# A change to a kernel

A Trainium2 kernel in Tile for eight cores. Each change is traced through the code before it is run; then its result is given, and at the end why.

## The inputs

From the reference program:

~~~python
kernel_name = 'mk_conv_preact_d1_conv_nhwc768_r2_8650c2'
_drawn_inputs = setup_float32
def setup_float32(seed: int=0):
    np.random.seed(seed)
    _w = jnp.asarray
    def _rec_inputs():
        import jax
        import jax.numpy as jnp
        _gk = jax.random.key(0)
        x = -0.0002221 + 1 * jax.random.normal(jax.random.fold_in(_gk, 1), (8, 32, 32, 384), jnp.float32)
        return x
    x = _rec_inputs()
    def _L0_conv_setup():
        import jax, jax.numpy as jnp
        import numpy as np
        DIM = 384
        NUM_BLOCKS = 4
        BLOCK = DIM // NUM_BLOCKS
        SCALE = 0.02
        def _block_mul(t, w):
            return jnp.einsum('...bd,bdk->...bk', t, w)
        key = jax.random.key(0)
        ks = jax.random.split(key, 7)
        x = jax.random.normal(ks[0], (8, 32, 32, DIM), dtype=jnp.float32)
        w1 = SCALE * jax.random.normal(ks[1], (2, NUM_BLOCKS, BLOCK, BLOCK), dtype=jnp.float32)
        b1 = SCALE * jax.random.normal(ks[2], (2, NUM_BLOCKS, BLOCK), dtype=jnp.float32)
        w2 = SCALE * jax.random.normal(ks[3], (2, NUM_BLOCKS, BLOCK, BLOCK), dtype=jnp.float32)
        b2 = SCALE * jax.random.normal(ks[4], (2, NUM_BLOCKS, BLOCK), dtype=jnp.float32)
        lim = 1.0 / np.sqrt(DIM)
        bias_w = jax.random.uniform(ks[5], (DIM, DIM), minval=-lim, maxval=lim, dtype=jnp.float32)
        bias_b = jax.random.uniform(ks[6], (DIM,), minval=-lim, maxval=lim, dtype=jnp.float32)
        return {'x': x, 'w1': w1, 'b1': b1, 'w2': w2, 'b2': b2, 'bias_w': bias_w, 'bias_b': bias_b}
    _L0_conv_all = _L0_conv_setup()
    _L0_conv_in = {k: v for k, v in _L0_conv_all.items() if k in ('w1', 'b1', 'w2', 'b2', 'bias_w', 'bias_b')}
    del _L0_conv_all
    return {'x': x, 'L0_conv_w1': _L0_conv_in['w1'], 'L0_conv_b1': _L0_conv_in['b1'], 'L0_conv_w2': _L0_conv_in['w2'], 'L0_conv_b2': _L0_conv_in['b2'], 'L0_conv_bias_w': _L0_conv_in['bias_w'], 'L0_conv_bias_b': _L0_conv_in['bias_b']}
def setup_float32(seed=0):
    import zlib
    import numpy as np
    out = dict(_drawn_inputs(seed))
    spreads = {}
    factors = {'L0_conv_b1': 8.0}
    for name, (base, spread) in spreads.items():
        noise = np.random.default_rng([zlib.crc32(name.encode()), seed]).standard_normal(out[name].shape)
        drawn = base * np.exp(spread * noise) if base else spread * noise
        out[name] = jnp.asarray(drawn.astype(out[name].dtype))
    for name, factor in factors.items():
        out[name] = (out[name] * factor).astype(out[name].dtype)
    return out
def setup_inputs():
    return {k: jnp.asarray(v).astype(jnp.bfloat16) for k, v in setup_float32(0).items()}
~~~

## The kernel

This version passes the check below.

~~~python
import numpy as np
import ml_dtypes
from concourse import mybir, bass
from concourse.libnrt import PhysicalAddress, get_dma_mask_from_physical, logical_to_physical_core_id
BF = mybir.dt.bfloat16
F32 = mybir.dt.float32
AF = mybir.ActivationFunctionType
ALU = mybir.AluOpType
def input_shard_spec():
    return {"x": (("core_a", "core_b", "hbm"), None, None, None)}
def _tables():
    th = 2 * np.pi / 32
    n = np.arange(32)
    D = np.zeros((4, 32, 16, 4, 2))
    for h4 in range(4):
        for k in range(16):
            D[h4, :, k, h4, 0] = np.cos(th * k * n)
            D[h4, :, k, h4, 1] = -np.sin(th * k * n)
        D[h4, :, 0, h4, 1] = np.cos(np.pi * n)
    D = D.reshape(128, 128)
    I = np.eye(128)
    C = np.cos(th * np.outer(n, n))
    S = np.sin(th * np.outer(n, n))
    G3 = np.zeros((2, 32, 2, 2, 2, 32))
    for k in range(2):
        G3[k, :, 0, 0, k] = C / 32
        G3[k, :, 0, 1, k] = -S / 32
        G3[k, :, 1, 0, k] = S / 32
        G3[k, :, 1, 1, k] = C / 32
    G32 = np.tile(G3[0][:, :, :, 0].reshape(32, 128), (4, 1))
    G3 = G3.reshape(2, 8, 4, 256).transpose(1, 0, 2, 3)
    G3 = np.tile(G3.reshape(64, 256), (2, 1))
    C5 = C.reshape(32, 4, 2, 4) / 32
    S5 = S.reshape(32, 4, 2, 4) / 32
    HA = np.zeros((2, 2, 32, 2, 2, 4, 2, 2, 4, 2))
    for k in range(2):
        for w in range(2):
            HA[k, w, :, k, 0, :, :, w, :, 0] = C5
            HA[k, w, :, k, 1, :, :, w, :, 0] = -S5
            HA[k, w, :, k, 0, :, :, w, :, 1] = S5
            HA[k, w, :, k, 1, :, :, w, :, 1] = C5
    H0 = HA[:, :, :, 0].copy()
    H0[0, 0, :, :, :, :, 0, :, 1] = 0
    HA = HA.reshape(128, 512)
    H0 = H0.reshape(128, 256)
    H16 = np.zeros((128, 4, 2, 2, 4, 2))
    H16[0:32, :, :, 0, :, 1] = C5
    H16[32:64, :, :, 0, :, 1] = -S5
    H16[65, :, :, 0, :, 0] = 1.0
    HB = np.zeros((128, 2, 2, 4, 2))
    HB[64, 0, :, 0, 1] = 1.0
    HB[66, 0, :, 0, 0] = 1.0
    H16[66, 0, 0, :, 0, 0] = 1.0
    H16[66, 0, 0, 0, 0, 1] = 1.0
    H16[64, 0, 0, 1, 0, 1] = 1.0
    H16 = H16.reshape(128, 128)
    HB = HB.reshape(128, 32)
    ind = np.zeros((128, 2, 8, 2, 4))
    ind[::32, :, 0, :, 0] = 32.0
    ind = ind.reshape(128, 128)
    ind16 = np.zeros((128, 32))
    ind16[::32, 0] = 32.0
    W7 = np.zeros((4, 2, 2, 4, 2, 2, 2, 4, 32))
    for p in range(8):
        for kk in range(2):
            kw = 2 * p + kk
            re = (1.0 if kw == 0 else 2.0) * np.cos(th * kw * n)
            im = np.cos(np.pi * n) if kw == 0 else -2.0 * np.sin(th * kw * n)
            for h4 in range(4):
                for e in range(2):
                    W7[p % 4, e, kk, h4, 0, p // 4, e, h4] = re
                    W7[p % 4, e, kk, h4, 1, p // 4, e, h4] = im
    W7 = W7.reshape(128, 512)
    g = np.arange(128) // 4
    A = (g[:, None] == g[None, :]) / 12288.0
    bf = lambda a: np.ascontiguousarray(a).astype(ml_dtypes.bfloat16)
    return (bf(np.concatenate([D, I], 1)),
            bf(np.concatenate([G3, G32, ind, ind16], 1)),
            bf(np.concatenate([HA, H0, H16, HB, W7], 1)), A.astype(np.float32))
def kernel(tc, ins, outs):
    nc = tc.nc
    x = ins["x"]
    out = outs[0]
    tA, tB, tC, tM = _tables()
    dA = nc.inline_tensor(tA, name="tab_a")
    dB = nc.inline_tensor(tB, name="tab_b")
    dC = nc.inline_tensor(tC, name="tab_c")
    dM = nc.inline_tensor(tM, name="tab_m")
    xv = x.rearrange("b h w c -> (b h w) c").rearrange("(t p) c -> p t c", p=128)
    ov = out.rearrange("b h w c -> (b h w) c").rearrange("(r t p) c -> r p t c", p=128, r=8)
    E = mybir.EngineType
    with tc.sbuf_pool(name="sb", bufs=1) as pool, tc.psum_pool(name="ps", bufs=2) as pp:
        def ps(tag):
            return pp.tile([128, 2, 512], F32, name="ps" + tag, tag=tag)
        xs = pool.tile([128, 8, 388], BF, name="xs")
        ta = pool.tile([128, 256], BF, name="ta")
        tb = pool.tile([128, 544], BF, name="tb")
        tcc = pool.tile([128, 1440], BF, name="tcc")
        mm = pool.tile([128, 128], F32, name="mm")
        w1r = pool.tile([128, 2, 3, 96], BF, name="w1r")
        w2i = pool.tile([128, 3, 96], BF, name="w2i")
        w2n = pool.tile([96, 2, 4, 96], BF, name="w2n")
        w4 = pool.tile([128, 2, 3, 192], BF, name="w4")
        bwn = pool.tile([128, 3, 384], BF, name="bwn")
        b1t = pool.tile([128, 2, 96], BF, name="b1t")
        b2i = pool.tile([128, 384], BF, name="b2i")
        b2c = pool.tile([96, 4], BF, name="b2c")
        eps = pool.tile([128, 1], F32, name="eps")
        scr = pool.tile([128, 2], F32, name="scr")
        wrm = pool.tile([128, 128], BF, name="wrm")
        T24 = pool.tile([128, 4, 96], BF, name="T24")
        gat = pool.tile([128, 8, 8, 384], BF, name="gat")
        osb = pool.tile([128, 8, 384], BF, name="osb")
        Dm = ta[:, 0:128]
        Id = ta[:, 128:256]
        G3 = tb[:, 0:256].rearrange("p (i n) -> p i n", i=2)
        G32 = tb[:, 256:384].rearrange("p (i n) -> p i n", i=2)
        IND = tb[:, 384:512]
        IND16 = tb[:, 512:544]
        HA = tcc[:, 0:512].rearrange("p (k i t m) -> p k i t m", k=2, i=2, t=4)
        H0 = tcc[:, 512:768].rearrange("p (i t m) -> p i t m", i=2, t=4)
        H16 = tcc[:, 768:896].rearrange("p (t m) -> p t m", t=4)
        HB = tcc[:, 896:928]
        W7 = tcc[:, 928:1440].rearrange("p (q e m) -> p q e m", q=2, e=2)
        nc.vector.memset(wrm[:], 0.0)
        nc.vector.memset(eps[:], 1e-5)
        nc.vector.memset(scr[:], 1.0)
        nc.vector.memset(xs[:, :, 384:388], 1.0)
        nc.gpsimd.memset(T24[:], 0.0)
        nc.scalar.activation(out=scr[:, 1:2], in_=scr[:, 0:1], func=AF.Sqrt)
        nc.sync.dma_start(out=ta[:], in_=dA[:, :])
        nc.scalar.dma_start(out=xs[:, 0:2, 0:384], in_=xv[:, 0:2])
        nc.sync.dma_start(out=xs[:, 2:4, 0:384], in_=xv[:, 2:4])
        nc.scalar.dma_start(out=xs[:, 4:6, 0:384], in_=xv[:, 4:6])
        nc.sync.dma_start(out=xs[:, 6:8, 0:384], in_=xv[:, 6:8])
        nc.sync.dma_start(out=w2n[:], in_=ins["L0_conv_w2"].rearrange("r b d k -> d r b k"))
        nc.sync.dma_start(out=mm[:], in_=dM[:, :])
        w1v = ins["L0_conv_w1"].rearrange("r b (i j) k -> (b i) r (j k)", j=3)
        w2v = ins["L0_conv_w2"].rearrange("r b (i j) k -> (b i) r j k", j=3)
        nc.sync.dma_start(out=w1r[:].rearrange("p r j k -> p r (j k)"), in_=w1v)
        nc.sync.dma_start(out=bwn[:], in_=ins["L0_conv_bias_w"].rearrange("(s p) c -> p s c", p=128))
        b2 = ins["L0_conv_b2"]
        nc.sync.dma_start(out=b2c[:], in_=b2[0].rearrange("b k -> k b"))
        T24f = T24[:].rearrange("p b k -> p (b k)")
        nc.sync.dma_start(out=b2i[64:65, :], in_=b2[1:2].rearrange("r b k -> r (b k)"))
        nc.sync.dma_start(out=T24f[66:67], in_=b2[0:1].rearrange("r b k -> r (b k)"))
        nc.sync.dma_start(out=tb[:], in_=dB[:, :])
        nc.sync.dma_start(out=b1t[0:128:32, :, :], in_=ins["L0_conv_b1"].rearrange("r b k -> b r k"))
        nc.sync.dma_start(out=w2i[:], in_=w2v[:, 1])
        nc.sync.dma_start(out=w4[:, 0, :, 0:96], in_=w2v[:, 0])
        nc.sync.dma_start(out=T24f[65:66],
                          in_=ins["L0_conv_bias_b"].rearrange("(o c) -> o c", o=1))
        nc.sync.dma_start(out=tcc[:], in_=dC[:, :])
        Y = pool.tile([128, 3, 1024], BF, name="Y")
        Yz = pool.tile([128, 3, 128], BF, name="Yz")
        Y16 = pool.tile([128, 3, 32], BF, name="Y16")
        Yr = Y[:].rearrange("p j (a g w h r) -> p j a g w h r", a=8, g=8, w=2, h=4)
        YW = Y[:].rearrange("p j (a g e) -> p (j a) g e", a=8, g=8)
        w1s = pool.tile([128, 2, 3, 192], BF, name="w1s")
        w2T = pool.tile([96, 2, 4, 96], BF, name="w2T")
        bwT = pool.tile([128, 3, 384], BF, name="bwT")
        bwS = pool.tile([128, 3, 384], BF, name="bwS")
        P = [pool.tile([128, 2, 2, 4, 96], BF, name=f"P{g}") for g in range(2)]
        P4 = pool.tile([128, 2, 96], BF, name="P4")
        R = [pool.tile([128, 3, 2, 4, 32], BF, name=f"R{t}") for t in range(4)]
        R4 = pool.tile([128, 3, 2, 32], BF, name="R4")
        T2 = [pool.tile([128, 2, 2, 4, 96], BF, name=f"T2{g}") for g in range(2)]
        U = [pool.tile([128, 2, 384], BF, name=f"U{t}") for t in range(4)]
        st = pool.tile([128, 2], F32, name="st")
        junk = pool.tile([128, 128], F32, name="junk")
        nm = pool.tile([128, 1], F32, name="nm")
        nm32 = pool.tile([128, 1], F32, name="nm32")
        nv = pool.tile([128, 1], F32, name="nv")
        sd = pool.tile([128, 1], F32, name="sd")
        rs = pool.tile([128, 1], F32, name="rs")
        mms = nc.tensor.matmul
        v, s = nc.vector, nc.scalar
        TT = [(1, 2), (3, 0)]
        with tc.manual_schedule(engines={E.PE, E.Activation, E.DVE}):
            gram = ps("b")
            for i in range(24):
                mms(gram[:, 1, 0:128], wrm[:], wrm[:], start=True, stop=True)
            for t2 in range(4):
                pt = ps("aaba"[t2])
                for tt in range(2):
                    t = 2 * t2 + tt
                    for j in range(3):
                        lw = xs[:, t, j:j + 382:3]
                        mms(pt[:, tt, j * 128:(j + 1) * 128], lw, Dm, start=True, stop=True)
                        mms(gram[:, 0, 0:129], lw, xs[:, t, j:j + 385:3], start=(t == 0 and j == 0), stop=(t == 7 and j == 2))
                for tt in range(2):
                    t = 2 * t2 + tt
                    src = pt[:, tt, 0:384].rearrange("p (a e) -> p a e", e=16)
                    dst = YW[:, :, t]
                    if tt == 0:
                        s.copy(out=dst, in_=src)
                    else:
                        v.tensor_copy(out=dst, in_=src)
            pw = ps("b")
            for r in range(2):
                for b in range(4):
                    mms(pw[0:96, r, b * 96:(b + 1) * 96], w2n[:, r, b], Id[0:96, 0:96], start=True, stop=True)
            s.mul(out=st[:, 0:1], in_=gram[:, 0, 128:129], mul=-1.0)
            v.tensor_tensor_reduce(out=junk[:], in0=gram[:, 0, 0:128], in1=Id, scale=1.0, scalar=0.0,
                                   op0=ALU.mult, op1=ALU.add, accum_out=st[:, 1:2])
            s.copy(out=w2T[:, 0], in_=pw[0:96, 0, 0:384].rearrange("p (b k) -> p b k", b=4))
            v.tensor_copy(out=w2T[:, 1], in_=pw[0:96, 1, 0:384].rearrange("p (b k) -> p b k", b=4))
            mms(gram[:, 1, 0:2], mm[:], st[:], start=True, stop=True)
            v.tensor_scalar(out=nv[:], in0=gram[:, 1, 0:1], scalar1=gram[:, 1, 0:1], scalar2=gram[:, 1, 1:2],
                            op0=ALU.mult, op1=ALU.subtract)
            v.tensor_scalar(out=nm32[:], in0=gram[:, 1, 0:1], scalar1=32.0, scalar2=None, op0=ALU.mult)
            s.activation(out=sd[:], in_=nv[:], func=AF.Sqrt, scale=-1.0, bias=eps[:])
            v.reciprocal(out=rs[:], in_=sd[:])
            s.mul(out=w1s[:, 1, :, 96:192], in_=w1r[:, 0], mul=rs[:])
            v.tensor_scalar(out=w1s[:, 0].rearrange("p j (r k) -> p r j k", r=2), in0=w1r[:], scalar1=rs[:],
                            scalar2=None, op0=ALU.mult)
            v.tensor_scalar(out=w1s[:, 1, :, 0:96], in0=w1r[:, 1], scalar1=rs[:], scalar2=-1.0,
                            op0=ALU.mult, op1=ALU.mult)
            v.tensor_scalar(out=Yr[:, :, 0, :, 0, :, 0], in0=Yr[:, :, 0, :, 0, :, 0], scalar1=nm32[:], scalar2=None,
                            op0=ALU.add)
            nc.gpsimd.tensor_copy(out=Y16[:].rearrange("p j (g h) -> p j g h", g=8), in_=Yr[:, :, 0, :, 0, :, 1])
            nc.gpsimd.tensor_copy(out=Yz[:], in_=Y[:, :, 1:256:2])
            nc.gpsimd.memset(Yz[:].rearrange("p j (a g w h) -> p j a g w h", a=2, g=8, w=2)[:, :, 0, :, 0, :], 0.0)
            pw2 = ps("a")
            for r in range(2):
                for j in range(3):
                    for b in range(4):
                        mms(pw2[32 * b:32 * b + 32, r, j * 96:(j + 1) * 96], w2T[:, r, b, j:j + 94:3], w2n[:, 1, b],
                            start=True, stop=True)
            s.copy(out=w4[:, 0, :, 96:192], in_=pw2[:, 0, 0:288].rearrange("p (j k) -> p j k", j=3))
            nc.gpsimd.tensor_scalar(out=w4[:, 1, :, 0:96], in0=w2i[:], scalar1=-1.0, scalar2=None, op0=ALU.mult)
            v.scalar_tensor_tensor(out=w4[:, 1, :, 96:192], in0=pw2[:, 1, 0:288].rearrange("p (j k) -> p j k", j=3),
                                   scalar=-1.0, in1=w4[:, 0, :, 0:96], op0=ALU.mult, op1=ALU.add)
            def bias_weights():
                for half in range(2):
                    pb = ps("b")
                    if half == 1:
                        for b in range(4):
                            mms(pb[64:65, 1, b * 96:(b + 1) * 96], b2c[:, b:b + 1], w2n[:, 1, b], start=True, stop=True)
                    for j in ((0, 1) if half == 0 else (2,)):
                        for sc in range(3):
                            mms(pb[:, j % 2, sc * 128:(sc + 1) * 128], bwn[:, sc, j:j + 382:3], Id, start=True, stop=True)
                    if half == 0:
                        s.copy(out=bwT[:, 0:2], in_=pb[:, 0:2, 0:384])
                    else:
                        v.tensor_copy(out=bwT[:, 2], in_=pb[:, 0, 0:384])
                        v.tensor_tensor(out=T24f[64:65], in0=pb[64:65, 1, 0:384], in1=b2i[64:65], op=ALU.add)
                nc.gpsimd.tensor_scalar(out=bwS[:], in0=bwT[:], scalar1=rs[:], scalar2=1.0 / 32, op0=ALU.mult, op1=ALU.mult)
            def evac(dst, src, eng):
                if eng == 0:
                    s.copy(out=dst, in_=src)
                else:
                    v.tensor_copy(out=dst, in_=src)
            def S2(g):
                pr = [ps("ab"[g]), ps("ab"[g])]
                if g == 0:
                    for r in range(2):
                        for step in range(4):
                            for b in range(4):
                                lo, hi = 32 * b, 32 * b + 32
                                o = pr[0][lo:hi, r, 384:480]
                                if step == 0:
                                    mms(o, IND16[lo:lo + 1, :], b1t[lo:lo + 1, r], start=True, stop=False,
                                        tile_position=(lo, lo))
                                else:
                                    mms(o, Y16[lo:hi, step - 1, :], w1s[lo:hi, 0, step - 1, 96 * r:96 * r + 96],
                                        start=False, stop=(step == 3), tile_position=(lo, lo))
                for i, t in enumerate(TT[g]):
                    for step in range(7):
                        for b in range(4):
                            o = pr[b // 2][:, b % 2, 192 * i:192 * i + 192]
                            lo, hi = 32 * b, 32 * b + 32
                            if step == 0:
                                mms(o, IND[lo:lo + 1, :], b1t[lo:lo + 1].rearrange("p r k -> p (r k)"),
                                    start=True, stop=False, tile_position=(lo, 0))
                                continue
                            ri, j = (step - 1) // 3, (step - 1) % 3
                            lw = Yz[lo:hi, j] if (t == 0 and ri) else Y[lo:hi, j, 256 * t + ri:256 * t + 256:2]
                            mms(o, lw, w1s[lo:hi, ri, j], start=False, stop=(step == 6), tile_position=(lo, 0))
                for k in range(2):
                    evac(P[g][:, :, :, 2 * k:2 * k + 2].rearrange("p t r b k -> p b (t r) k"),
                         pr[k][:, :, 0:384].rearrange("p b (a k) -> p b a k", a=4), k)
                if g == 0:
                    evac(P4[:], pr[0][:, :, 384:480], 0)
            def S3(g):
                pr = [ps("ab"[g]), ps("ab"[g])]
                if g == 1:
                    for j in range(3):
                        for ri in range(2):
                            for b in range(4):
                                lo, hi = 32 * b, 32 * b + 32
                                o = pr[0][lo:hi, j // 2, 384 + 64 * (j % 2):448 + 64 * (j % 2)]
                                mms(o, P4[lo:hi, ri, j:j + 94:3],
                                    G32[lo:hi, ri],
                                    start=(ri == 0), stop=(ri == 1), tile_position=(lo, lo))
                for i in range(2):
                    for j in range(3):
                        for ri in range(2):
                            for k in range(2):
                                lo, hi = 64 * k, 64 * k + 64
                                mms(pr[i][:, k, j * 128:(j + 1) * 128],
                                    P[g][lo:hi, i, ri].rearrange("p b k -> p (b k)")[:, j:j + 382:3], G3[lo:hi, ri],
                                    start=(ri == 0), stop=(ri == 1), tile_position=(lo, 0))
                if g == 1:
                    s.activation(out=R4[:, 0:2].rearrange("p j r n -> p (j r n)"), in_=pr[0][:, 0, 384:512], func=AF.Relu)
                    s.activation(out=R4[:, 2].rearrange("p r n -> p (r n)"), in_=pr[0][:, 1, 384:448], func=AF.Relu)
                for i, t in enumerate(TT[g]):
                    src = pr[i][:, :, 0:384].rearrange("p k (a n) -> p k a n", a=6)
                    dst = R[t][:].rearrange("p j r (k w) n -> p k (j r) (w n)", k=2)
                    if i == 0:
                        s.activation(out=dst, in_=src, func=AF.Relu)
                    else:
                        v.tensor_scalar(out=dst, in0=src, scalar1=0.0, scalar2=None, op0=ALU.max)
            def S4(g):
                pr = [ps("ab"[g]), ps("ab"[g])]
                if g == 1:
                    for r in range(2):
                        for j in range(3):
                            for ri in range(2):
                                for b in range(4):
                                    lo, hi = 32 * b, 32 * b + 32
                                    mms(pr[b // 2][32 * r:32 * r + 32, b % 2, 384:480], R4[lo:hi, j, ri],
                                        w4[lo:hi, ri, j, 96 * r:96 * r + 96], start=(j == 0 and ri == 0),
                                        stop=(j == 2 and ri == 1), tile_position=(lo, 32 * r))
                for i, t in enumerate(TT[g]):
                    for j in range(3):
                        for ri in range(2):
                            for b in range(4):
                                lo, hi = 32 * b, 32 * b + 32
                                mms(pr[b // 2][:, b % 2, 192 * i:192 * i + 192], R[t][lo:hi, j, ri].rearrange("p g k -> p (g k)"),
                                    w4[lo:hi, ri, j], start=(j == 0 and ri == 0), stop=(j == 2 and ri == 1),
                                    tile_position=(lo, 0))
                if g == 1:
                    for k in range(2):
                        evac(T24[0:64, 2 * k:2 * k + 2], pr[k][0:64, :, 384:480], k)
                for k in range(2):
                    evac(T2[g][:, :, :, 2 * k:2 * k + 2].rearrange("p t r b k -> p b (t r) k"),
                         pr[k][:, :, 0:384].rearrange("p b (a k) -> p b a k", a=4), k)
            def bias(TP, q, pu):
                for j in range(3):
                    for i in range(4):
                        o = 128 * (4 * q + i) + 32 * TP
                        mms(pu[32 * i:32 * i + 32, q, 0:384], Y[:, j, o:o + 32], bwS[:, j], start=(j == 0), stop=False,
                            tile_position=(0, 32 * i))
            def S5(TP, q, pu):
                if TP == 0 or q == 0:
                    for i in range(4):
                        if q == 0 and i == 0 or TP == 0:
                            mms(pu[32 * i:32 * i + 32, q, 0:384], H16[:, TP] if q == 0 and i == 0 else HB, T24f,
                                start=False, stop=False, tile_position=(0, 32 * i))
                for ri in range(2):
                    for i in range(4):
                        p = 4 * q + i
                        t, k = p // 2, p % 2
                        g = 0 if t in TT[0] else 1
                        mms(pu[32 * i:32 * i + 32, q, 0:384], H0[:, ri, TP] if p == 0 else HA[:, k, ri, TP],
                            T2[g][:, TT[g].index(t), ri].rearrange("p b k -> p (b k)"),
                            start=False, stop=(ri == 1), tile_position=(0, 32 * i))
                evac(U[TP][:, q], pu[:, q, 0:384], q)
            def S7(TP):
                po = ps("b")
                for e in range(2):
                    for q in range(2):
                        mms(po[:, e, 0:384], W7[:, q, e], U[TP][:, q], start=(q == 0), stop=(q == 1))
                for e in range(2):
                    v.tensor_tensor(out=osb[:, 2 * TP + e], in0=po[:, e, 0:384], in1=xs[:, 2 * TP + e, 0:384], op=ALU.add)
            bias_weights()
            S2(0)
            S2(1)
            S3(0)
            S3(1)
            S4(0)
            S4(1)
            pu = [ps("a")]
            bias(0, 0, pu[0])
            bias(0, 1, pu[0])
            S5(0, 0, pu[0])
            S5(0, 1, pu[0])
            for TP in range(4):
                if TP < 3:
                    pu.append(ps("a"))
                    bias(TP + 1, 0, pu[TP + 1])
                S7(TP)
                if TP < 3:
                    bias(TP + 1, 1, pu[TP + 1])
                    S5(TP + 1, 0, pu[TP + 1])
                    S5(TP + 1, 1, pu[TP + 1])
        with tc.collective(replica_groups=[list(range(8))], shared_outs=[gat[:]], sems=8) as cc:
            for arm in tc.SwitchCoreId([E.Pool, E.SP]):
                rank = arm.logical % 8
                node = arm.node_id_4
                phys = lambda lg: logical_to_physical_core_id(lg, node, trn_type="TRN2")
                root = phys(arm.logical - rank)
                if rank:
                    dst = PhysicalAddress.from_phys(root, node_id=node)
                    mask = get_dma_mask_from_physical(arm.pa.phys, root)
                    for T in range(8):
                        cc.remote_dma(gat[:, T, rank], osb[:, T], remote_sem=cc.sems[T],
                                      pid=dst.pnc, routing_id=dst.rid, dma_engine_mask=mask)
                else:
                    cc.wait_entry_barrier(synchronizes=[gat[:]])
                    inc = sum(bin(get_dma_mask_from_physical(phys(arm.logical + r), root)).count("1") for r in range(1, 8))
                    for T in range(8):
                        nc.sync.dma_start(out=ov[0][:, T], in_=osb[:, T])
                        if T % 2:
                            for T1 in (T - 1, T):
                                cc.wait_inc(cc.sems[T1], inc, acquire=[gat[:, T1]])
                                nc.sync.dma_start(out=ov[1:8, :, T1].rearrange("r p c -> p r c"), in_=gat[:, T1, 1:8])
~~~

## The check

Each version is built for the chip and then run in the instruction-level simulator with its race detector on. The run must end, and the outputs must be finite and agree with the reference within bounds. A version can fail by a data race, a semaphore race, a deadlock, NaN or inf, wrong values, a read of memory that it has not written, or a refusal by the build. The simulator fills memory that was never written with NaN and refuses most reads of bytes that still belong to an earlier tile. Tile gives a tile its slot at its first write; tiles of one tag take their slots in the order in which the code first writes them, while other ready work may be reordered; a deadlock over slots is found when the kernel is built.

## Change 1, to the kernel above

~~~diff
--- before.py
+++ after.py
@@ -55,11 +55,11 @@
     H16[64, 0, 0, 1, 0, 1] = 1.0
     H16 = H16.reshape(128, 128)
     HB = HB.reshape(128, 32)
-    ind = np.zeros((128, 2, 8, 2, 4))
-    ind[::32, :, 0, :, 0] = 32.0
-    ind = ind.reshape(128, 128)
-    ind16 = np.zeros((128, 32))
-    ind16[::32, 0] = 32.0
+    ind = np.zeros((4, 8, 8, 2, 4, 2))
+    ind[:, :, 0, :, 0, 0] = 32.0
+    ind16 = np.zeros((4, 32))
+    ind16[:, 0] = 32.0
+    ind = np.concatenate([ind.reshape(1, 4096), ind16.reshape(1, 128)], 1)
     W7 = np.zeros((4, 2, 2, 4, 2, 2, 2, 4, 32))
     for p in range(8):
         for kk in range(2):
@@ -71,42 +71,45 @@
                     W7[p % 4, e, kk, h4, 0, p // 4, e, h4] = re
                     W7[p % 4, e, kk, h4, 1, p // 4, e, h4] = im
     W7 = W7.reshape(128, 512)
-    g = np.arange(128) // 4
+    g = np.arange(96) // 12
     A = (g[:, None] == g[None, :]) / 12288.0
     bf = lambda a: np.ascontiguousarray(a).astype(ml_dtypes.bfloat16)
     return (bf(np.concatenate([D, I], 1)),
-            bf(np.concatenate([G3, G32, ind, ind16], 1)),
-            bf(np.concatenate([HA, H0, H16, HB, W7], 1)), A.astype(np.float32))
+            bf(np.concatenate([G3, G32], 1)),
+            bf(np.concatenate([HA, H0, H16, HB, W7], 1)), A.astype(np.float32), bf(ind))
 def kernel(tc, ins, outs):
     nc = tc.nc
     x = ins["x"]
     out = outs[0]
-    tA, tB, tC, tM = _tables()
+    tA, tB, tC, tM, tI = _tables()
     dA = nc.inline_tensor(tA, name="tab_a")
     dB = nc.inline_tensor(tB, name="tab_b")
     dC = nc.inline_tensor(tC, name="tab_c")
     dM = nc.inline_tensor(tM, name="tab_m")
+    dI = nc.inline_tensor(tI, name="tab_i")
     xv = x.rearrange("b h w c -> (b h w) c").rearrange("(t p) c -> p t c", p=128)
     ov = out.rearrange("b h w c -> (b h w) c").rearrange("(r t p) c -> r p t c", p=128, r=8)
     E = mybir.EngineType
     with tc.sbuf_pool(name="sb", bufs=1) as pool, tc.psum_pool(name="ps", bufs=2) as pp:
         def ps(tag):
             return pp.tile([128, 2, 512], F32, name="ps" + tag, tag=tag)
-        xs = pool.tile([128, 8, 388], BF, name="xs")
+        xs = pool.tile([128, 8, 384], BF, name="xs")
         ta = pool.tile([128, 256], BF, name="ta")
-        tb = pool.tile([128, 544], BF, name="tb")
+        tb = pool.tile([128, 384], BF, name="tb")
         tcc = pool.tile([128, 1440], BF, name="tcc")
-        mm = pool.tile([128, 128], F32, name="mm")
-        w1r = pool.tile([128, 2, 3, 96], BF, name="w1r")
+        mm = pool.tile([96, 96], F32, name="mm")
+        xsq = pool.tile([128, 8, 384], BF, name="xsq")
+        w1n = pool.tile([96, 2, 4, 96], BF, name="w1n")
+        w1m = pool.tile([96, 4, 2, 96], BF, name="w1m")
         w2i = pool.tile([128, 3, 96], BF, name="w2i")
         w2n = pool.tile([96, 2, 4, 96], BF, name="w2n")
         w4 = pool.tile([128, 2, 3, 192], BF, name="w4")
         bwn = pool.tile([128, 3, 384], BF, name="bwn")
-        b1t = pool.tile([128, 2, 96], BF, name="b1t")
         b2i = pool.tile([128, 384], BF, name="b2i")
         b2c = pool.tile([96, 4], BF, name="b2c")
         eps = pool.tile([128, 1], F32, name="eps")
         scr = pool.tile([128, 2], F32, name="scr")
+        ones = pool.tile([128, 1], BF, name="ones")
         wrm = pool.tile([128, 128], BF, name="wrm")
         T24 = pool.tile([128, 4, 96], BF, name="T24")
         gat = pool.tile([128, 8, 8, 384], BF, name="gat")
@@ -115,8 +118,6 @@
         Id = ta[:, 128:256]
         G3 = tb[:, 0:256].rearrange("p (i n) -> p i n", i=2)
         G32 = tb[:, 256:384].rearrange("p (i n) -> p i n", i=2)
-        IND = tb[:, 384:512]
-        IND16 = tb[:, 512:544]
         HA = tcc[:, 0:512].rearrange("p (k i t m) -> p k i t m", k=2, i=2, t=4)
         H0 = tcc[:, 512:768].rearrange("p (i t m) -> p i t m", i=2, t=4)
         H16 = tcc[:, 768:896].rearrange("p (t m) -> p t m", t=4)
@@ -125,19 +126,30 @@
         nc.vector.memset(wrm[:], 0.0)
         nc.vector.memset(eps[:], 1e-5)
         nc.vector.memset(scr[:], 1.0)
-        nc.vector.memset(xs[:, :, 384:388], 1.0)
+        nc.vector.memset(ones[:], 1.0)
         nc.gpsimd.memset(T24[:], 0.0)
         nc.scalar.activation(out=scr[:, 1:2], in_=scr[:, 0:1], func=AF.Sqrt)
+        Y = pool.tile([97, 4, 1024], BF, name="Y")
+        Yz = pool.tile([96, 4, 128], BF, name="Yz")
+        Y16 = pool.tile([97, 4, 32], BF, name="Y16")
+        Yr = Y[0:96].rearrange("p j (a g w h r) -> p j a g w h r", a=8, g=8, w=2, h=4)
+        YW = Y[0:96].rearrange("p j (a g e) -> p (j a) g e", a=8, g=8)
+        w1s = pool.tile([97, 4, 2, 192], BF, name="w1s")
         nc.sync.dma_start(out=ta[:], in_=dA[:, :])
         nc.scalar.dma_start(out=xs[:, 0:2, 0:384], in_=xv[:, 0:2])
         nc.sync.dma_start(out=xs[:, 2:4, 0:384], in_=xv[:, 2:4])
         nc.scalar.dma_start(out=xs[:, 4:6, 0:384], in_=xv[:, 4:6])
         nc.sync.dma_start(out=xs[:, 6:8, 0:384], in_=xv[:, 6:8])
+        w1 = ins["L0_conv_w1"]
+        nc.sync.dma_start(out=w1n[:], in_=w1.rearrange("r b d k -> d r b k"))
+        nc.sync.dma_start(out=mm[:], in_=dM[:, :])
         nc.sync.dma_start(out=w2n[:], in_=ins["L0_conv_w2"].rearrange("r b d k -> d r b k"))
-        nc.sync.dma_start(out=mm[:], in_=dM[:, :])
-        w1v = ins["L0_conv_w1"].rearrange("r b (i j) k -> (b i) r (j k)", j=3)
+        nc.sync.dma_start(out=w1m[:, :, 1, :], in_=w1[0].rearrange("b d k -> d b k"))
+        nc.sync.dma_start(out=Y[96:97].rearrange("p j n -> p (j n)"), in_=dI[:, 0:4096])
+        nc.sync.dma_start(out=Y16[96:97].rearrange("p j n -> p (j n)"), in_=dI[:, 4096:4224])
+        for r in range(2):
+            nc.sync.dma_start(out=w1s[96:97, :, 0, 96 * r:96 * r + 96], in_=ins["L0_conv_b1"][r:r + 1])
         w2v = ins["L0_conv_w2"].rearrange("r b (i j) k -> (b i) r j k", j=3)
-        nc.sync.dma_start(out=w1r[:].rearrange("p r j k -> p r (j k)"), in_=w1v)
         nc.sync.dma_start(out=bwn[:], in_=ins["L0_conv_bias_w"].rearrange("(s p) c -> p s c", p=128))
         b2 = ins["L0_conv_b2"]
         nc.sync.dma_start(out=b2c[:], in_=b2[0].rearrange("b k -> k b"))
@@ -145,138 +157,140 @@
         nc.sync.dma_start(out=b2i[64:65, :], in_=b2[1:2].rearrange("r b k -> r (b k)"))
         nc.sync.dma_start(out=T24f[66:67], in_=b2[0:1].rearrange("r b k -> r (b k)"))
         nc.sync.dma_start(out=tb[:], in_=dB[:, :])
-        nc.sync.dma_start(out=b1t[0:128:32, :, :], in_=ins["L0_conv_b1"].rearrange("r b k -> b r k"))
         nc.sync.dma_start(out=w2i[:], in_=w2v[:, 1])
         nc.sync.dma_start(out=w4[:, 0, :, 0:96], in_=w2v[:, 0])
         nc.sync.dma_start(out=T24f[65:66],
                           in_=ins["L0_conv_bias_b"].rearrange("(o c) -> o c", o=1))
         nc.sync.dma_start(out=tcc[:], in_=dC[:, :])
-        Y = pool.tile([128, 3, 1024], BF, name="Y")
-        Yz = pool.tile([128, 3, 128], BF, name="Yz")
-        Y16 = pool.tile([128, 3, 32], BF, name="Y16")
-        Yr = Y[:].rearrange("p j (a g w h r) -> p j a g w h r", a=8, g=8, w=2, h=4)
-        YW = Y[:].rearrange("p j (a g e) -> p (j a) g e", a=8, g=8)
-        w1s = pool.tile([128, 2, 3, 192], BF, name="w1s")
         w2T = pool.tile([96, 2, 4, 96], BF, name="w2T")
-        bwT = pool.tile([128, 3, 384], BF, name="bwT")
-        bwS = pool.tile([128, 3, 384], BF, name="bwS")
+        bwS = pool.tile([96, 4, 384], BF, name="bwS")
         P = [pool.tile([128, 2, 2, 4, 96], BF, name=f"P{g}") for g in range(2)]
         P4 = pool.tile([128, 2, 96], BF, name="P4")
         R = [pool.tile([128, 3, 2, 4, 32], BF, name=f"R{t}") for t in range(4)]
         R4 = pool.tile([128, 3, 2, 32], BF, name="R4")
         T2 = [pool.tile([128, 2, 2, 4, 96], BF, name=f"T2{g}") for g in range(2)]
         U = [pool.tile([128, 2, 384], BF, name=f"U{t}") for t in range(4)]
-        st = pool.tile([128, 2], F32, name="st")
-        junk = pool.tile([128, 128], F32, name="junk")
-        nm = pool.tile([128, 1], F32, name="nm")
-        nm32 = pool.tile([128, 1], F32, name="nm32")
-        nv = pool.tile([128, 1], F32, name="nv")
-        sd = pool.tile([128, 1], F32, name="sd")
-        rs = pool.tile([128, 1], F32, name="rs")
+        dcs = pool.tile([96, 4, 32], F32, name="dcs")
+        st = pool.tile([96, 8], F32, name="st")
+        nm32 = pool.tile([96, 4], F32, name="nm32")
+        m2 = pool.tile([96, 4], F32, name="m2")
+        nv = pool.tile([96, 4], F32, name="nv")
+        sd = pool.tile([96, 4], F32, name="sd")
+        rs = pool.tile([96, 4], F32, name="rs")
+        sm = pool.tile([96, 8], F32, name="sm")
+        rs32 = pool.tile([96, 4], F32, name="rs32")
         mms = nc.tensor.matmul
         v, s = nc.vector, nc.scalar
         TT = [(1, 2), (3, 0)]
         with tc.manual_schedule(engines={E.PE, E.Activation, E.DVE}):
-            gram = ps("b")
-            for i in range(24):
-                mms(gram[:, 1, 0:128], wrm[:], wrm[:], start=True, stop=True)
-            for t2 in range(4):
-                pt = ps("aaba"[t2])
-                for tt in range(2):
-                    t = 2 * t2 + tt
-                    for j in range(3):
-                        lw = xs[:, t, j:j + 382:3]
-                        mms(pt[:, tt, j * 128:(j + 1) * 128], lw, Dm, start=True, stop=True)
-                        mms(gram[:, 0, 0:129], lw, xs[:, t, j:j + 385:3], start=(t == 0 and j == 0), stop=(t == 7 and j == 2))
-                for tt in range(2):
-                    t = 2 * t2 + tt
-                    src = pt[:, tt, 0:384].rearrange("p (a e) -> p a e", e=16)
-                    dst = YW[:, :, t]
-                    if tt == 0:
-                        s.copy(out=dst, in_=src)
-                    else:
-                        v.tensor_copy(out=dst, in_=src)
-            pw = ps("b")
-            for r in range(2):
-                for b in range(4):
-                    mms(pw[0:96, r, b * 96:(b + 1) * 96], w2n[:, r, b], Id[0:96, 0:96], start=True, stop=True)
-            s.mul(out=st[:, 0:1], in_=gram[:, 0, 128:129], mul=-1.0)
-            v.tensor_tensor_reduce(out=junk[:], in0=gram[:, 0, 0:128], in1=Id, scale=1.0, scalar=0.0,
-                                   op0=ALU.mult, op1=ALU.add, accum_out=st[:, 1:2])
-            s.copy(out=w2T[:, 0], in_=pw[0:96, 0, 0:384].rearrange("p (b k) -> p b k", b=4))
-            v.tensor_copy(out=w2T[:, 1], in_=pw[0:96, 1, 0:384].rearrange("p (b k) -> p b k", b=4))
-            mms(gram[:, 1, 0:2], mm[:], st[:], start=True, stop=True)
-            v.tensor_scalar(out=nv[:], in0=gram[:, 1, 0:1], scalar1=gram[:, 1, 0:1], scalar2=gram[:, 1, 1:2],
-                            op0=ALU.mult, op1=ALU.subtract)
-            v.tensor_scalar(out=nm32[:], in0=gram[:, 1, 0:1], scalar1=32.0, scalar2=None, op0=ALU.mult)
-            s.activation(out=sd[:], in_=nv[:], func=AF.Sqrt, scale=-1.0, bias=eps[:])
-            v.reciprocal(out=rs[:], in_=sd[:])
-            s.mul(out=w1s[:, 1, :, 96:192], in_=w1r[:, 0], mul=rs[:])
-            v.tensor_scalar(out=w1s[:, 0].rearrange("p j (r k) -> p r j k", r=2), in0=w1r[:], scalar1=rs[:],
-                            scalar2=None, op0=ALU.mult)
-            v.tensor_scalar(out=w1s[:, 1, :, 0:96], in0=w1r[:, 1], scalar1=rs[:], scalar2=-1.0,
-                            op0=ALU.mult, op1=ALU.mult)
-            v.tensor_scalar(out=Yr[:, :, 0, :, 0, :, 0], in0=Yr[:, :, 0, :, 0, :, 0], scalar1=nm32[:], scalar2=None,
-                            op0=ALU.add)
-            nc.gpsimd.tensor_copy(out=Y16[:].rearrange("p j (g h) -> p j g h", g=8), in_=Yr[:, :, 0, :, 0, :, 1])
-            nc.gpsimd.tensor_copy(out=Yz[:], in_=Y[:, :, 1:256:2])
-            nc.gpsimd.memset(Yz[:].rearrange("p j (a g w h) -> p j a g w h", a=2, g=8, w=2)[:, :, 0, :, 0, :], 0.0)
-            pw2 = ps("a")
-            for r in range(2):
-                for j in range(3):
-                    for b in range(4):
-                        mms(pw2[32 * b:32 * b + 32, r, j * 96:(j + 1) * 96], w2T[:, r, b, j:j + 94:3], w2n[:, 1, b],
-                            start=True, stop=True)
-            s.copy(out=w4[:, 0, :, 96:192], in_=pw2[:, 0, 0:288].rearrange("p (j k) -> p j k", j=3))
-            nc.gpsimd.tensor_scalar(out=w4[:, 1, :, 0:96], in0=w2i[:], scalar1=-1.0, scalar2=None, op0=ALU.mult)
-            v.scalar_tensor_tensor(out=w4[:, 1, :, 96:192], in0=pw2[:, 1, 0:288].rearrange("p (j k) -> p j k", j=3),
-                                   scalar=-1.0, in1=w4[:, 0, :, 0:96], op0=ALU.mult, op1=ALU.add)
-            def bias_weights():
-                for half in range(2):
-                    pb = ps("b")
-                    if half == 1:
-                        for b in range(4):
-                            mms(pb[64:65, 1, b * 96:(b + 1) * 96], b2c[:, b:b + 1], w2n[:, 1, b], start=True, stop=True)
-                    for j in ((0, 1) if half == 0 else (2,)):
-                        for sc in range(3):
-                            mms(pb[:, j % 2, sc * 128:(sc + 1) * 128], bwn[:, sc, j:j + 382:3], Id, start=True, stop=True)
-                    if half == 0:
-                        s.copy(out=bwT[:, 0:2], in_=pb[:, 0:2, 0:384])
-                    else:
-                        v.tensor_copy(out=bwT[:, 2], in_=pb[:, 0, 0:384])
-                        v.tensor_tensor(out=T24f[64:65], in0=pb[64:65, 1, 0:384], in1=b2i[64:65], op=ALU.add)
-                nc.gpsimd.tensor_scalar(out=bwS[:], in0=bwT[:], scalar1=rs[:], scalar2=1.0 / 32, op0=ALU.mult, op1=ALU.mult)
             def evac(dst, src, eng):
                 if eng == 0:
                     s.copy(out=dst, in_=src)
                 else:
                     v.tensor_copy(out=dst, in_=src)
+            SQ = "pvpapvpa"
+            sp = ps("b")
+            for i in range(24):
+                mms(sp[:, 1, 0:128], wrm[:], wrm[:], start=True, stop=True)
+            mms(sp[0:96, 0, 0:4], wrm[:, 0:96], wrm[:, 0:4], start=True, stop=False)
+            pts = []
+            for t2 in range(4):
+                pt = ps("aaba"[t2])
+                for tt in range(2):
+                    t = 2 * t2 + tt
+                    for b in range(4):
+                        mms(pt[0:96, tt, b * 128:(b + 1) * 128], xs[:, t, 96 * b:96 * b + 96], Dm, start=True, stop=True)
+                for tt in range(2):
+                    t = 2 * t2 + tt
+                    if SQ[t] == "a":
+                        s.activation(out=xsq[:, t], in_=xs[:, t], func=AF.Square)
+                    elif SQ[t] == "v":
+                        v.tensor_tensor(out=xsq[:, t], in0=xs[:, t], in1=xs[:, t], op=ALU.mult)
+                    else:
+                        nc.gpsimd.tensor_tensor(out=xsq[:, t], in0=xs[:, t], in1=xs[:, t], op=ALU.mult)
+                for tt in range(2):
+                    t = 2 * t2 + tt
+                    dsrc = pt[0:96, tt].rearrange("p (b n) -> p b n", b=4)[:, :, 0:8:2]
+                    src = pt[0:96, tt].rearrange("p (a e) -> p a e", e=16)
+                    evac(dcs[:, :, 4 * t:4 * t + 4], dsrc, tt)
+                    if t2 < 3:
+                        evac(YW[:, :, t], src, tt)
+                    else:
+                        pts.append((YW[:, :, t], src, tt))
+            for t in range(8):
+                for b in range(4):
+                    mms(sp[0:96, 0, b:b + 1], xsq[:, t, 96 * b:96 * b + 96], ones[:], start=False, stop=(t == 7 and b == 3))
+            pw = ps("a")
+            for r in range(2):
+                for b in range(4):
+                    mms(pw[0:96, r, b * 96:(b + 1) * 96], w2n[:, r, b], Id[0:96, 0:96], start=True, stop=True)
+            v.tensor_reduce(out=st[:, 0:4], in_=dcs[:], axis=mybir.AxisListType.X, op=ALU.add)
+            s.copy(out=st[:, 4:8], in_=sp[0:96, 0, 0:4])
+            evac(*pts[0])
+            evac(*pts[1])
+            for b in range(4):
+                mms(sp[64:65, 1, 8 + b * 96:8 + (b + 1) * 96], b2c[:, b:b + 1], w2n[:, 1, b], start=True, stop=True)
+            mms(sp[0:96, 1, 0:8], mm[:], st[:], start=True, stop=True)
+            s.copy(out=w2T[:, 0], in_=pw[0:96, 0, 0:384].rearrange("p (b k) -> p b k", b=4))
+            v.tensor_copy(out=sm[:], in_=sp[0:96, 1, 0:8])
+            v.tensor_tensor(out=m2[:], in0=sm[:, 0:4], in1=sm[:, 0:4], op=ALU.mult)
+            v.tensor_tensor(out=nv[:], in0=m2[:], in1=sm[:, 4:8], op=ALU.subtract)
+            s.activation(out=sd[:], in_=nv[:], func=AF.Sqrt, scale=-1.0, bias=eps[0:96])
+            v.tensor_scalar(out=nm32[:], in0=sm[:, 0:4], scalar1=-32.0, scalar2=None, op0=ALU.mult)
+            v.reciprocal(out=rs[:], in_=sd[:])
+            for b in range(4):
+                d0 = w1s[0:96, b, 0].rearrange("p (r k) -> p r k", r=2)
+                d1 = w1s[0:96, b, 1].rearrange("p (r k) -> p r k", r=2)
+                if b < 3:
+                    v.tensor_scalar(out=d0, in0=w1n[:, :, b], scalar1=rs[:, b:b + 1], scalar2=None, op0=ALU.mult)
+                    (v.tensor_scalar(out=d1, in0=w1m[:, b], scalar1=rs[:, b:b + 1], scalar2=None, op0=ALU.mult) if b % 2 == 0
+                     else s.mul(out=d1, in_=w1m[:, b], mul=rs[:, b:b + 1]))
+                else:
+                    s.mul(out=d0, in_=w1n[:, :, b], mul=rs[:, b:b + 1])
+                    s.mul(out=d1, in_=w1m[:, b], mul=rs[:, b:b + 1])
+            v.tensor_scalar(out=rs32[:], in0=rs[:], scalar1=1.0 / 32, scalar2=None, op0=ALU.mult)
+            nc.gpsimd.tensor_scalar(out=w1m[:, :, 0], in0=w1n[:, 1], scalar1=-1.0, scalar2=None, op0=ALU.mult)
+            nc.gpsimd.tensor_copy(out=Y16[0:96].rearrange("p j (g h) -> p j g h", g=8), in_=Yr[:, :, 0, :, 0, :, 1])
+            nc.gpsimd.tensor_copy(out=Yz[:], in_=Y[0:96, :, 1:256:2])
+            nc.gpsimd.memset(Yz[:].rearrange("p j (a g w h) -> p j a g w h", a=2, g=8, w=2)[:, :, 0, :, 0, :], 0.0)
+            for b in range(4):
+                nc.gpsimd.tensor_scalar(out=Yr[:, b, 0, :, 0, :, 0], in0=Yr[:, b, 0, :, 0, :, 0], scalar1=nm32[:, b:b + 1],
+                                        scalar2=None, op0=ALU.add)
+            nc.gpsimd.tensor_scalar(out=w4[:, 1, :, 0:96], in0=w2i[:], scalar1=-1.0, scalar2=None, op0=ALU.mult)
+            v.tensor_copy(out=w2T[:, 1], in_=pw[0:96, 1, 0:384].rearrange("p (b k) -> p b k", b=4))
+            v.tensor_tensor(out=T24f[64:65], in0=sp[64:65, 1, 8:392], in1=b2i[64:65], op=ALU.add)
+            def w2_combine():
+                pw2 = ps("b")
+                for r in range(2):
+                    for j in range(3):
+                        for b in range(4):
+                            mms(pw2[32 * b:32 * b + 32, r, j * 96:(j + 1) * 96], w2T[:, r, b, j:j + 94:3], w2n[:, 1, b],
+                                start=True, stop=True)
+                s.copy(out=w4[:, 0, :, 96:192], in_=pw2[:, 0, 0:288].rearrange("p (j k) -> p j k", j=3))
+                v.scalar_tensor_tensor(out=w4[:, 1, :, 96:192], in0=pw2[:, 1, 0:288].rearrange("p (j k) -> p j k", j=3),
+                                       scalar=-1.0, in1=w4[:, 0, :, 0:96], op0=ALU.mult, op1=ALU.add)
+            def bias_weights(h):
+                pb = ps("b")
+                for b in (2 * h, 2 * h + 1):
+                    for sc in range(3):
+                        mms(pb[0:96, b % 2, sc * 128:(sc + 1) * 128], bwn[:, sc, 96 * b:96 * b + 96], Id, start=True, stop=True)
+                s.mul(out=bwS[:, 2 * h], in_=pb[0:96, 0, 0:384], mul=rs32[:, 2 * h:2 * h + 1])
+                v.tensor_scalar(out=bwS[:, 2 * h + 1], in0=pb[0:96, 1, 0:384], scalar1=rs32[:, 2 * h + 1:2 * h + 2],
+                                scalar2=None, op0=ALU.mult)
             def S2(g):
                 pr = [ps("ab"[g]), ps("ab"[g])]
                 if g == 0:
                     for r in range(2):
-                        for step in range(4):
-                            for b in range(4):
-                                lo, hi = 32 * b, 32 * b + 32
-                                o = pr[0][lo:hi, r, 384:480]
-                                if step == 0:
-                                    mms(o, IND16[lo:lo + 1, :], b1t[lo:lo + 1, r], start=True, stop=False,
-                                        tile_position=(lo, lo))
-                                else:
-                                    mms(o, Y16[lo:hi, step - 1, :], w1s[lo:hi, 0, step - 1, 96 * r:96 * r + 96],
-                                        start=False, stop=(step == 3), tile_position=(lo, lo))
-                for i, t in enumerate(TT[g]):
-                    for step in range(7):
                         for b in range(4):
-                            o = pr[b // 2][:, b % 2, 192 * i:192 * i + 192]
                             lo, hi = 32 * b, 32 * b + 32
-                            if step == 0:
-                                mms(o, IND[lo:lo + 1, :], b1t[lo:lo + 1].rearrange("p r k -> p (r k)"),
-                                    start=True, stop=False, tile_position=(lo, 0))
-                                continue
-                            ri, j = (step - 1) // 3, (step - 1) % 3
-                            lw = Yz[lo:hi, j] if (t == 0 and ri) else Y[lo:hi, j, 256 * t + ri:256 * t + 256:2]
-                            mms(o, lw, w1s[lo:hi, ri, j], start=False, stop=(step == 6), tile_position=(lo, 0))
+                            mms(pr[0][lo:hi, r, 384:480], Y16[:, b], w1s[:, b, 0, 96 * r:96 * r + 96], start=True, stop=True,
+                                tile_position=(0, lo))
+                for b in range(4):
+                    for i, t in enumerate(TT[g]):
+                        o = pr[b // 2][:, b % 2, 192 * i:192 * i + 192]
+                        mms(o, Y[:, b, 256 * t:256 * t + 256:2], w1s[:, b, 0], start=True, stop=False)
+                        mms(o, Yz[:, b] if t == 0 else Y[0:96, b, 256 * t + 1:256 * t + 256:2], w1s[0:96, b, 1],
+                            start=False, stop=True)
                 for k in range(2):
                     evac(P[g][:, :, :, 2 * k:2 * k + 2].rearrange("p t r b k -> p b (t r) k"),
                          pr[k][:, :, 0:384].rearrange("p b (a k) -> p b a k", a=4), k)
@@ -337,10 +351,10 @@
                     evac(T2[g][:, :, :, 2 * k:2 * k + 2].rearrange("p t r b k -> p b (t r) k"),
                          pr[k][:, :, 0:384].rearrange("p b (a k) -> p b a k", a=4), k)
             def bias(TP, q, pu):
-                for j in range(3):
+                for b in range(4):
                     for i in range(4):
                         o = 128 * (4 * q + i) + 32 * TP
-                        mms(pu[32 * i:32 * i + 32, q, 0:384], Y[:, j, o:o + 32], bwS[:, j], start=(j == 0), stop=False,
+                        mms(pu[32 * i:32 * i + 32, q, 0:384], Y[0:96, b, o:o + 32], bwS[:, b], start=(b == 0), stop=False,
                             tile_position=(0, 32 * i))
             def S5(TP, q, pu):
                 if TP == 0 or q == 0:
@@ -356,7 +370,9 @@
                         mms(pu[32 * i:32 * i + 32, q, 0:384], H0[:, ri, TP] if p == 0 else HA[:, k, ri, TP],
                             T2[g][:, TT[g].index(t), ri].rearrange("p b k -> p (b k)"),
                             start=False, stop=(ri == 1), tile_position=(0, 32 * i))
-                evac(U[TP][:, q], pu[:, q, 0:384], q)
+            def evU(TP, pu):
+                for q in range(2):
+                    evac(U[TP][:, q], pu[:, q, 0:384], q)
             def S7(TP):
                 po = ps("b")
                 for e in range(2):
@@ -364,8 +380,10 @@
                         mms(po[:, e, 0:384], W7[:, q, e], U[TP][:, q], start=(q == 0), stop=(q == 1))
                 for e in range(2):
                     v.tensor_tensor(out=osb[:, 2 * TP + e], in0=po[:, e, 0:384], in1=xs[:, 2 * TP + e, 0:384], op=ALU.add)
-            bias_weights()
+            w2_combine()
+            bias_weights(0)
             S2(0)
+            bias_weights(1)
             S2(1)
             S3(0)
             S3(1)
@@ -376,6 +394,7 @@
             bias(0, 1, pu[0])
             S5(0, 0, pu[0])
             S5(0, 1, pu[0])
+            evU(0, pu[0])
             for TP in range(4):
                 if TP < 3:
                     pu.append(ps("a"))
@@ -385,6 +404,7 @@
                     bias(TP + 1, 1, pu[TP + 1])
                     S5(TP + 1, 0, pu[TP + 1])
                     S5(TP + 1, 1, pu[TP + 1])
+                    evU(TP + 1, pu[TP + 1])
         with tc.collective(replica_groups=[list(range(8))], shared_outs=[gat[:]], sems=8) as cc:
             for arm in tc.SwitchCoreId([E.Pool, E.SP]):
                 rank = arm.logical % 8
~~~

### Trace

1. Hunks in order.
   - `_tables`: `ind` becomes one row of 4096 + 128 values; `A` becomes 96x96 with groups of 12; `tab_b` loses its indicator columns; a fifth table `dI` appears.
   - Tiles: `xs` loses its ones column; `xsq`, `w1n`, `w1m`, `ones` are new; `mm` is [96, 96]; `w1r` and `b1t` go.
   - `Y`, `Y16`, `w1s` become 97 partitions by 4 blocks, with row 96 filled by DMA.
   - Statistics: `gram` is replaced by `sp` (tag b), `dcs`, `st[96, 8]`, `sm`, `rs[96, 4]`.
   - Weight scaling: `w1s` is built from `w1n` and `w1m`, per block.
   - `pw` moves to tag a; `pw2` moves into `w2_combine` on tag b; `bias_weights(h)` writes `bwS` straight from PSUM.
   - `S2` contracts over 97 and 96 rows; `bias` runs over 4 blocks; `evU` is split out of `S5`; the call order changes.

2. Channel layout. Before, partition p of slice j held channel 3p+j. Now partition p of block b holds channel 96b+p. A group of 12 channels lies in partitions 12m to 12m+11 of one block, so `g = np.arange(96) // 12` fits, and 12 channels x 1024 tokens gives the 12288 divisor.

3. Does the bias row land on the old columns? A `Y` column is 128a+16g+8w+2h+r. The old indicator set g=0, h=0 for all a, w on the real columns. `ind[:, :, 0, :, 0, 0] = 32.0` sets the same ones with r=0. Row 0 of `dI` is 4096 + 128 = 4224 wide, matching `dI[:, 0:4096]` and `dI[:, 4096:4224]`. `w1s[96:97, :, 0, 96 * r:96 * r + 96]` receives b1[r] as (1, 4, 96). The imaginary matmul uses `w1s[0:96, b, 1]`, so row 96 of that half is not needed.

4. Statistics. `dsrc` takes columns 0, 2, 4, 6 of each block: k=0, real, four h values. First trip, t=0, fills `dcs[:, :, 0:4]`; t=3 fills 12:16; t=7 fills 28:32. All 32 are written before `v.tensor_reduce`. `sm[:, 0:4]` is the mean, and `nm32` is -32 times it; `nv` is mean squared minus the second moment, and `scale=-1.0` gives variance plus eps. Signs agree with the old code, where the sum itself was negated.

5. Could the sum of squares lose its bits? `sp[0:96, 0, 0:4]` opens with `start=True` on zero weights, bank 0. The 32 later matmuls carry `start=False`, each to one column. The Trainium skill's PSUM page states that `first_mm` clears a whole 2 KiB bank over the quadrants written; the warm-up, `b2c` and `mm` matmuls all target `sp[..., 1, ...]`, the other bank. No clearing reaches bank 0.

6. Bank 1 of `sp` holds columns 0:8 (statistics) and 8:392 at partition 64 (b2 product). Their `start=True` flags clear bits, not data, and neither accumulates over several matmuls. 392 is below 512.

7. Slots. Tag b: `sp` slot 0, `pt` for t2=2 slot 1, then `pw2` takes the t2=2 slot, released before `sp`, and `bias_weights(0)` takes `sp`'s slot after `T24f[64:65]` is computed. Tag a: t2=0, t2=1, then t2=3 reuses the first and `pw` the second; `S2(0)` needs the t2=3 tile, released by `evac(*pts[0])` and `evac(*pts[1])`, and `pw`, released by the second `w2T` copy. Each release precedes its new use on the fixed engine orders, so no cycle appears.

8. Now each new name's writers before its first read. `w1n` is one full DMA. `ones` is a memset. `xsq[:, t]` is written for all t by Pool, DVE or ScalarE per `"pvpapvpa"`. `w1m` is [96, 4, 2, 96]. Its DMA is `out=w1m[:, :, 1, :]`, index 1 of dimension 2 only. Who writes index 0?

9. The only other writer is `nc.gpsimd.tensor_scalar(out=w1m[:, :, 0], in0=w1n[:, 1], scalar1=-1.0, ...)`. It stands after `v.tensor_scalar(out=rs32[:], ...)`, hence after the whole `for b in range(4)` loop. That loop reads `in0=w1m[:, b]` for b=0, `in_=w1m[:, b]` for b=1, b=2 on DVE again, and b=3 on ScalarE. Each read covers both indices of dimension 2, 192 elements per partition; the first 96 are unwritten in program order.

10. Could Pool run earlier, being outside the `manual_schedule` engines? Dependencies come from the access history as the code issues the instructions. The write comes after four reads of the same bytes, so it is a write after read: Pool must wait for the loop's reads. Reordering therefore cannot place the negation first. The bytes of `w1m[:, :, 0]` at the b=0 read were written by nothing: no memset of `w1m` exists, and the pool has one buffer.

11. Consequence. At b=0 `d1` is `w1s[0:96, 0, 1]` split into r; its r=0 half, 96 columns on 96 partitions, is rs times never-written bytes, which are NaN in the simulator. `S2` would then use these as the moving operand in `mms(o, Yz[:, b] if t == 0 else Y[0:96, ...], w1s[0:96, b, 1], ...)`, spoiling every real hidden output. The other d1 half has the w1[0] DMA and is sound.

12. Remaining places. `Y16` and `Yz` copies read r=1 columns, while the `nm32` add touches r=0, so their order is harmless. The add precedes the `S2` and `bias` reads in code order. `bwS` blocks 0 to 3 are all written by the two `bias_weights` calls before `bias(0, 0, ...)`. `S2` groups run start then stop back to back per `o`, and the `Y16` outputs are finished single matmuls, so a later `start=True` in their bank costs nothing. `evU` evacuates after both `S5` halves have stopped. GpSimd touches no PSUM operand: its operands, `xsq`, `Yz`, `w1m`, `w4` among them, are all SBUF.

13. Weighing. Layout, sums, slots and banks close. The read of `w1m[:, b]` before `w1m[:, :, 0]` is written is certain on every schedule, since program order fixes it as read first. It is met in the scaling loop, ahead of any output; NaN would be its later symptom. The forecast is a failure by a read of memory that was never written.

Verdict before the run: it reads memory that it has not written, or goes out of bounds (chance of passing: 4 in 100).

### Result

The version read memory that it had not written, or went out of bounds.

~~~text
concourse.bass_interp.WorkerFailure: Worker process crashed during simulation: 1 (exit code 1), 2 (exit code 1), 3 (exit code 1), 4 (exit code 1), 5 (exit code 1), 6 (exit code 1), 7 (exit code 1), 8 (exit code 1)
Worker 1 raised RuntimeError: Attempt to read data for sbuf tensor w1m_107 (id: 13) accessed memory that's partially uninitialized
(The other workers' errors are in this exception's `raised`, and on stderr.)
~~~

## Trying a fix

Steps 8 to 11 found this fault: `w1m_107` in the message is the tile `w1m`, whose index 0 half is unwritten when the scaling loop reads `w1m[:, b]`. The repair must issue the Pool negation before that loop, so all four blocks are filled first.

~~~diff
--- before.py
+++ after.py
@@ -238,4 +238,5 @@
             s.activation(out=sd[:], in_=nv[:], func=AF.Sqrt, scale=-1.0, bias=eps[0:96])
             v.tensor_scalar(out=nm32[:], in0=sm[:, 0:4], scalar1=-32.0, scalar2=None, op0=ALU.mult)
+            nc.gpsimd.tensor_scalar(out=w1m[:, :, 0], in0=w1n[:, 1], scalar1=-1.0, scalar2=None, op0=ALU.mult)
             v.reciprocal(out=rs[:], in_=sd[:])
             for b in range(4):
@@ -250,5 +251,4 @@
                     s.mul(out=d1, in_=w1m[:, b], mul=rs[:, b:b + 1])
             v.tensor_scalar(out=rs32[:], in0=rs[:], scalar1=1.0 / 32, scalar2=None, op0=ALU.mult)
-            nc.gpsimd.tensor_scalar(out=w1m[:, :, 0], in0=w1n[:, 1], scalar1=-1.0, scalar2=None, op0=ALU.mult)
             nc.gpsimd.tensor_copy(out=Y16[0:96].rearrange("p j (g h) -> p j g h", g=8), in_=Yr[:, :, 0, :, 0, :, 1])
             nc.gpsimd.tensor_copy(out=Yz[:], in_=Y[0:96, :, 1:256:2])
~~~

The negation now precedes every read of `w1m`, so each reader waits for both halves, and the halves become -w1[1] and w1[0] as the old code had them. The negation needs only the `w1n` DMA and holds no PSUM slot, so it adds no cycle. The remaining risk is a fault in the new statistics or in the 97-row contraction that the stop had hidden; the layout and the signs check out, so a pass is likely. Chance of passing: 90 in 100.

The patched version passed the check.

The run confirms that with the negation issued ahead of the scaling loop the version ends with correct values; nothing was run on a chip. The patch cures the fault: it moves one line, so DVE and ScalarE now wait for Pool's write, which the data requires. It gives up no part of the change. The line could also stand right after the `w1n` DMA, its one input.

## Why change 1 failed

The deciding rule, that a read needs an earlier write in program order, comes from the code and the message. Tile takes its dependencies from that order, so a write issued later waits for the read and cannot supply it.

Before the change, `w1r` was filled whole by one DMA, and the sign was applied inside the scaling instruction by `scalar2=-1.0`, so no half of the operand had a second writer.

On a chip (not run) the r=0 half of `w1s[0:96, b, 1]` would be rs times whatever SBUF held, so the hidden values would be wrong.

The trace in hindsight. The forecast was right. Steps 8 to 10 decided it. One clause is too wide: step 11 says that every real hidden output is spoiled, but the `Y16` matmuls that fill `P4` read only `w1s[:, b, 0, ...]`, which the missing write does not touch. The forecast did not rest on it. Step 11's 96 unwritten columns per block and the column counts 4224 and 392 recount correctly. Its NaN spread into `S2` was never reached, the run stopping at the read. The result settles the doubt in step 10 about Pool running early. Steps 5 to 7 and 12 found nothing else in slots, banks or layout; the patched version, which passed with only this line moved, bears that out in the simulator, though neither run shows which slot each tile named in step 7 took. No second fault was named, and no step rested on left-out lines.

To carry over. When a change fills a new tile by parts, list each part's writer and check that it stands in program order before the first read that covers that part; under Tile a later write waits for that read, whatever engine carries it.
